# A change to a kernel

A Trainium2 kernel in Tile for eight cores. Each change is traced through the code before it is run; then its result is given, and at the end why.

## The inputs

From the reference program:

~~~python
kernel_name = 'mk_audio_tower_d1_tok_audfeat512_r4_164f15'
~~~

The reference program's inputs, by name, type and shape, before any split over the cores:

~~~text
x: bfloat16 [64, 512, 128]
L0_tok_W0: bfloat16 [128, 1024]
L0_tok_b0: bfloat16 [128]
L0_tok_pos0: bfloat16 [1, 127, 128]
L0_tok_W1: bfloat16 [128, 2048]
L0_tok_b1: bfloat16 [128]
L0_tok_pos1: bfloat16 [1, 63, 128]
L0_tok_W2: bfloat16 [128, 4096]
L0_tok_b2: bfloat16 [128]
L0_tok_pos2: bfloat16 [1, 31, 128]
L0_tok_scale_emb: bfloat16 [3, 128]
L0_attn_W_qkv: bfloat16 [128, 1536]
L0_attn_W_out: bfloat16 [512, 128]
L0_attn_b_out: bfloat16 [128]
L0_ffn_gate_w: bfloat16 [8, 128]
L0_ffn_gate_b: bfloat16 [8]
L0_ffn_sw1: bfloat16 [2, 512, 128]
L0_ffn_sb1: bfloat16 [2, 512]
L0_ffn_sw2: bfloat16 [2, 128, 512]
L0_ffn_sb2: bfloat16 [2, 128]
L0_ffn_rw1: bfloat16 [8, 512, 128]
L0_ffn_rb1: bfloat16 [8, 512]
L0_ffn_rw2: bfloat16 [8, 128, 512]
L0_ffn_rb2: bfloat16 [8, 128]
~~~

## The kernel

This version passes the check below.

~~~python
import numpy as np
import concourse.tile as tile
from concourse import mybir, bass
AX = ("core_a", "core_b", "hbm")
BF = mybir.dt.bfloat16
F32 = mybir.dt.float32
H16 = mybir.dt.float16
ALU = mybir.AluOpType
ACT = mybir.ActivationFunctionType
X = mybir.AxisListType.X
NT = 221
G = 4
GC = 2 * NT
SEG = [(0, 127, 4, 8), (127, 63, 8, 16), (190, 31, 16, 32)]
def input_shard_spec():
    return {"x": (AX, None, None)}
def kernel(tc, ins, outs):
    nc = tc.nc
    out = outs[0]
    PS = bass.MemoryType.PSUM
    from contextlib import ExitStack
    es = ExitStack()
    with es:
        cp = es.enter_context(tc.tile_pool(name="const", bufs=1))
        wk = es.enter_context(tc.tile_pool(name="work", bufs=2))
        zp = es.enter_context(tc.tile_pool(name="zp", bufs=4, space=PS))
        mp = es.enter_context(tc.tile_pool(name="mp", bufs=3, space=PS))
        rp = es.enter_context(tc.tile_pool(name="rp", bufs=1, space=PS))
        ident = nc.inline_tensor(np.eye(128, dtype=np.float32), name="ident_np")
        idb = cp.tile([128, 128], BF, name="idb")
        nc.gpsimd.dma_start(idb[:], ident[:])
        idh = cp.tile([128, 128], H16, name="idh")
        nc.vector.tensor_copy(idh[:], idb[:])
        mhalf = cp.tile([128, 4], F32, name="mhalf")
        nc.vector.memset(mhalf[:], -0.5)
        ones1 = cp.tile([1, 128], BF, name="ones1")
        nc.vector.memset(ones1[:], 1.0)
        xT = cp.tile([128, 1, 4096], BF, name="xT")
        WT = [cp.tile([128, 8 * 2 ** i, 128], BF, name=f"WT{i}") for i in range(3)]
        xf = ins["x"].rearrange("b t f -> (b t) f")
        nc.sync.dma_start_transpose(xT[:, :, 0:2048], xf[0:2048, :])
        for i in range(3):
            nc.sync.dma_start_transpose(WT[i][:], ins[f"L0_tok_W{i}"][:, :])
        xv = xT[:].rearrange("p o (b t) -> p (o b) t", t=512)
        posT = cp.tile([128, NT], F32, name="posT")
        for i, (o, n, s, T) in enumerate(SEG):
            pt = cp.tile([128, 128], BF, name=f"pt{i}")
            nc.gpsimd.dma_start(pt[:n, :], ins[f"L0_tok_pos{i}"][0, :, :])
            bs = cp.tile([128, 2], BF, name=f"bs{i}")
            nc.gpsimd.dma_start(bs[:, 0:1], ins[f"L0_tok_b{i}"][:].rearrange("(d o) -> d o", o=1))
            nc.gpsimd.dma_start(bs[:, 1:2], ins["L0_tok_scale_emb"][i, :].rearrange("(d o) -> d o", o=1))
            ps = mp.tile([128, 512], BF, name="mm")
            nc.tensor.transpose(ps[:, :n], pt[:n, :], idb[:n, :n])
            bsum = wk.tile([128, 1], F32, name="bsum")
            nc.vector.tensor_tensor(bsum[:], bs[:, 0:1], bs[:, 1:2], op=ALU.add)
            nc.vector.tensor_scalar(posT[:, o:o + n], ps[:, :n], bsum[:], None, op0=ALU.add)
        wqkv = cp.tile([128, 1536], BF, name="wqkv")
        nc.gpsimd.dma_start(wqkv[:], ins["L0_attn_W_qkv"][:, :])
        hT = cp.tile([128, 8, 256], H16, name="hT")
        nc.vector.memset(hT[:, :, NT:], 0.0)
        hTok = cp.tile([128, 8, 2, 128], H16, name="hTok")
        h2 = cp.tile([128, 8, 2, 128], F32, name="h2")
        fin = cp.tile([128, 8, 256], BF, name="fin")
        W1T = cp.tile([128, 10, 512], BF, name="W1T")
        W2T = cp.tile([128, 4, 10, 128], BF, name="W2T")
        b1T = cp.tile([128, 40], F32, name="b1T")
        gwT = cp.tile([128, 8], BF, name="gwT")
        gb = cp.tile([128, 8], BF, name="gb")
        sb2 = cp.tile([2, 128], BF, name="sb2")
        ones2 = cp.tile([2, 128], BF, name="ones2")
        rb2 = cp.tile([8, 128], BF, name="rb2")
        def load_ffn():
            nc.sync.dma_start_transpose(W1T[:, 0:2, :].rearrange("p e f -> p (e f)").unsqueeze(1), ins["L0_ffn_sw1"].rearrange("e f d -> (e f) d"))
            nc.sync.dma_start_transpose(W1T[:, 2:10, :].rearrange("p e f -> p (e f)").unsqueeze(1), ins["L0_ffn_rw1"].rearrange("e f d -> (e f) d"))
            nc.sync.dma_start_transpose(W2T[:, :, 0:2, :].rearrange("p c e d -> p c (e d)"), ins["L0_ffn_sw2"].rearrange("e d f -> (e d) f"))
            nc.sync.dma_start_transpose(W2T[:, :, 2:10, :].rearrange("p c e d -> p c (e d)"), ins["L0_ffn_rw2"].rearrange("e d f -> (e d) f"))
            b1n = cp.tile([40, 128], BF, name="b1n")
            nc.scalar.dma_start(b1n[0:8, :], ins["L0_ffn_sb1"].rearrange("e (c p) -> (e c) p", p=128))
            nc.scalar.dma_start(b1n[8:40, :], ins["L0_ffn_rb1"].rearrange("e (c p) -> (e c) p", p=128))
            ps = mp.tile([128, 512], BF, name="mm")
            nc.tensor.transpose(ps[:, :40], b1n[:], idb[:40, :40])
            nc.vector.tensor_copy(b1T[:], ps[:, :40])
            gwn = cp.tile([8, 128], BF, name="gwn")
            nc.scalar.dma_start(gwn[:], ins["L0_ffn_gate_w"][:, :])
            ps = mp.tile([128, 512], BF, name="mm")
            nc.tensor.transpose(ps[:, :8], gwn[:], idb[:8, :8])
            nc.vector.tensor_copy(gwT[:], ps[:, :8])
            nc.scalar.dma_start(gb[:], ins["L0_ffn_gate_b"].rearrange("(o d) -> o d", o=1).to_broadcast([128, 8]))
            nc.scalar.dma_start(sb2[:], ins["L0_ffn_sb2"][:, :])
            nc.vector.memset(ones2[:], 1.0)
            nc.scalar.dma_start(rb2[:], ins["L0_ffn_rb2"][:, :])
        def embed(H, step=4):
            for i, (o, n, s, T) in enumerate(SEG):
                ps = mp.tile([128, 512], F32, name="mm")
                for t in range(T):
                    nc.tensor.matmul(ps[:, :4 * n].rearrange("p (b n) -> p b n", b=4), WT[i][:, t, :],
                                     xv[:, 4 * H:4 * H + 4, t:t + s * (n - 1) + 1:s], start=t == 0, stop=t == T - 1)
                    if t % step == step - 1 and t < T - 1:
                        yield
                for g in range(2):
                    ov = hT[:, 4 * H + 2 * g:4 * H + 2 * g + 2, o:o + n]
                    iv = ps[:, 2 * g * n:2 * (g + 1) * n].rearrange("p (b n) -> p b n", b=2)
                    pv = posT[:, o:o + n].unsqueeze(1).to_broadcast([128, 2, n])
                    nc.vector.tensor_tensor(ov, iv, pv, op=ALU.add)
                yield
        def layernorm(src, dst, tag, n=4):
            st = wk.tile([128, 4, 6], F32, name="st" + tag)
            mv = wk.tile([128, 4, 2], F32, name="mv" + tag)
            for c in range(n):
                nc.vector.bn_stats(st[:, c, :], src[:, c, :])
            for c in range(n):
                nc.vector.bn_aggr(mv[:, c, :], st[:, c, :])
            rs = wk.tile([128, 4], F32, name="rs" + tag)
            nc.gpsimd.tensor_scalar(rs[:, :n], mv[:, :n, 1], 1e-5, None, op0=ALU.add)
            nc.gpsimd.tensor_tensor(rs[:, :n], rs[:, :n], mhalf[:, :n], op=ALU.pow)
            yield
            for c in range(n):
                nc.vector.tensor_scalar(dst[:, c, :], src[:, c, :], mv[:, c, 0:1], rs[:, c:c + 1], op0=ALU.subtract, op1=ALU.mult)
        def run(*gens):
            gens = [list_steps(x) for x in gens]
            pos = [0.0] * len(gens)
            live = [True] * len(gens)
            while any(live):
                k = min((i for i in range(len(gens)) if live[i]), key=lambda i: pos[i])
                try:
                    if len(gens[k]) > 2:
                        with tc.high_priority(offset=gens[k][2]):
                            next(gens[k][0])
                    else:
                        next(gens[k][0])
                    pos[k] += 1.0 / gens[k][1]
                except StopIteration:
                    live[k] = False
        def list_steps(x):
            return x
        def take(it, n):
            for _ in range(n):
                try:
                    yield next(it)
                except StopIteration:
                    return
        run((embed(0, 99), 3))
        wout = cp.tile([128, 4, 128], BF, name="wout")
        nc.gpsimd.dma_start(wout[:], ins["L0_attn_W_out"].rearrange("(c p) d -> p c d", p=128))
        bout = cp.tile([128, 128], BF, name="bout")
        nc.gpsimd.dma_start(bout[:], ins["L0_attn_b_out"].rearrange("(o d) -> o d", o=1).to_broadcast([128, 128]))
        NA = 4
        Abuf = [cp.tile([128, 8, 256], H16, name=f"A{i}") for i in range(NA)]
        for a in Abuf:
            nc.vector.memset(a[:], 0.0)
        k8 = np.arange(1, 9, dtype=np.float32)
        invk_np = nc.inline_tensor(np.tile(1.0 / k8, (128, 4)).astype(np.float32), name="invk_np")
        invk = cp.tile([128, 32], F32, name="invk")
        nc.gpsimd.dma_start(invk[:], invk_np[:])
        rst_np = nc.inline_tensor(np.tile((np.arange(8) != 0).astype(np.float32), (128, 4)), name="rst_np")
        rst = cp.tile([128, 32], F32, name="rst")
        nc.gpsimd.dma_start(rst[:], rst_np[:])
        def const(name, arr, dt):
            t = cp.tile(list(arr.shape), dt, name=name)
            src = nc.inline_tensor(np.ascontiguousarray(arr.astype(np.float32)), name=name + "_np")
            nc.gpsimd.dma_start(t[:], src[:])
            return t
        r128 = np.arange(128)
        tri = const("tri", r128[:, None] < r128[None, :], H16)
        iota16 = const("iota16", np.tile(np.arange(1, 17), (128, 1)), F32)
        hmask = const("hmask", -1.0 * (((r128[:, None] // 16) % 4) == (np.arange(256)[None, :] // 64)).reshape(128, 2, 128), F32)
        k16 = np.arange(16)
        invk16 = const("invk16", np.tile(1.0 / (k16 + 1), (128, 1)), F32)
        rst16 = const("rst16", np.tile(k16 != 0, (128, 1)), F32)
        ones128 = cp.tile([128, 128], H16, name="ones128")
        nc.vector.memset(ones128[:], 1.0)
        errA = cp.tile([128, 8, 16], F32, name="errA")
        errS = cp.tile([128, 8], F32, name="errS")
        c8b = [cp.tile([128, 2, 8, 8], F32, name=f"c8_{i}") for i in range(2)]
        ntb = [cp.tile([128, 2, 8], F32, name=f"nt_{i}") for i in range(2)]
        smb = [cp.tile([128, 2, 8], F32, name=f"sm8_{i}") for i in range(2)]
        for i in range(2):
            nc.gpsimd.memset(c8b[i][:], 0.0)
            nc.gpsimd.memset(ntb[i][:], -1.0)
            nc.gpsimd.memset(smb[i][:], 0.0)
        ebase = cp.tile([128, 32], F32, name="ebase")
        nc.gpsimd.memset(ebase[:], float(np.e))
        qkv = {}
        OTs = {}
        ATd = {}
        IM = (128, NT - 128)
        xnTs = {}
        lastT = [None]
        def tk(t, b0, nb):
            return t[:, b0:b0 + nb].rearrange("p b c d -> p (b c) d")
        def preA(g):
            hg = tk(hTok, 2 * g, 2)
            hTf = hT[:, 2 * g:2 * g + 2].rearrange("p b t -> p (b t)")
            if g == 0:
                pt = mp.tile([128, 512], H16, name="mm")
                for c in range(4):
                    nc.tensor.transpose(pt[:, c * 128:(c + 1) * 128], hTf[:, c * 128:(c + 1) * 128], idh[:])
                nc.scalar.copy(hg.rearrange("p c d -> p (c d)"), pt[:])
            else:
                nc.sync.dma_start_transpose(hg, hTf)
            yield
            xn = wk.tile([128, 4, 128], H16, name="xn")
            yield from layernorm(hg, xn[:], "1")
            nc.gpsimd.tensor_tensor(tk(h2, 2 * g, 2), hg, bout[:].unsqueeze(1).to_broadcast([128, 4, 128]), op=ALU.add)
            xnT = wk.tile([128, 512], H16, name="xnT")
            xnTs[g] = xnT
            if g == 0:
                pt = mp.tile([128, 512], H16, name="mm")
                for c in range(4):
                    nc.tensor.transpose(pt[:, c * 128:(c + 1) * 128], xn[:, c, :], idh[:])
                nc.scalar.copy(xnT[:], pt[:])
            else:
                for c in range(4):
                    lastT[0] = nc.sync.dma_start_transpose(xnT[:, c * 128:(c + 1) * 128].unsqueeze(1), xn[:, c, :])
            yield
        def preB(g):
            xnT = xnTs[g]
            qk = wk.tile([128, 8, GC], H16, name="qk")
            v = wk.tile([128, 2, 2, 512], H16, name="v")
            qkv[g] = (qk, v)
            work = [("q", c, 0) for c in (0, 4, 1, 5, 2, 6, 3, 7)] + [("v", b, jc) for b in range(2) for jc in range(2)]
            for i in range(0, 12, 2):
                for kind, c, jc in work[i:i + 2]:
                    ps = mp.tile([128, 512], F32, name="mm")
                    if kind == "q":
                        nc.tensor.matmul(ps[:, :GC].rearrange("p (b n) -> p b n", b=2), wqkv[:, c * 128:(c + 1) * 128], xnT[:].rearrange("p (b t) -> p b t", b=2)[:, :, :NT], start=True, stop=True)
                        nc.scalar.activation(qk[:, c, :], ps[:, :GC], ACT.Copy, scale=0.125 if c < 4 else 1.0)
                    else:
                        nc.tensor.matmul(ps[:IM[jc], :], xnT[:, c * 256 + jc * 128:c * 256 + jc * 128 + IM[jc]], wqkv[:, 1024:1536], start=True, stop=True)
                        nc.scalar.activation(v[:IM[jc], c, jc, :], ps[:IM[jc], :], ACT.Copy)
                yield
        def s1all():
            zs = {}
            def zmm(q):
                B, r = divmod(q, 4)
                it, quad = divmod(r, 2)
                g, b = divmod(B, 2)
                qk = qkv[g][0]
                im = IM[it]
                z = [zp.tile([128, 512], F32, name="z") for _ in range(2)]
                zs[q] = z
                for hp in range(2):
                    for par in range(2):
                        c = quad * 2 + hp
                        nc.tensor.matmul(z[par][:im, hp * NT:(hp + 1) * NT],
                                         qk[par * 64:par * 64 + 64, c, b * NT + it * 128:b * NT + it * 128 + im],
                                         qk[par * 64:par * 64 + 64, 4 + c, b * NT:(b + 1) * NT], start=True, stop=True)
            zmm(0)
            for q in range(32):
                B, r = divmod(q, 4)
                it, quad = divmod(r, 2)
                im = IM[it]
                A = Abuf[(2 * B + it) % NA]
                c8 = c8b[B % 2]
                nt = ntb[B % 2]
                sm8 = smb[B % 2]
                z = zs.pop(q)
                if q < 31:
                    zmm(q + 1)
                for par in range(2):
                    for hp in range(2):
                        nc.vector.max(c8[:im, it, quad * 4 + hp * 2 + par, :], z[par][:im, hp * NT:(hp + 1) * NT])
                    if par == 0:
                        yield
                q4 = slice(quad * 4, quad * 4 + 4)
                cs = wk.tile([128, 4, 8], F32, name="cs")
                csf = cs[:im].rearrange("p a b -> p (a b)")
                nc.vector.tensor_tensor_scan(csf, rst[:im], c8[:im, it, q4, :].rearrange("p a b -> p (a b)"), 0.0, op0=ALU.mult, op1=ALU.add)
                nc.vector.scalar_tensor_tensor(csf, csf, -1.0, invk[:im], op0=ALU.add, op1=ALU.mult)
                nc.vector.tensor_reduce(nt[:im, it, q4], cs[:im], axis=X, op=ALU.max, negate=True)
                yield
                for par in range(2):
                    for hp in range(2):
                        hh = quad * 4 + hp * 2 + par
                        nc.scalar.activation(A[:im, hh, :NT], z[par][:im, hp * NT:(hp + 1) * NT], ACT.Relu, bias=nt[:im, it, hh:hh + 1], accum_out=sm8[:im, it, hh:hh + 1])
                    if par == 0:
                        yield
                if quad == 1:
                    AT = wk.tile([128, 16, 128], H16, name="AT", bufs=4)
                    ir = 128 if it == 0 else 96
                    nc.sync.dma_start_transpose(AT[:, :, :ir], A[:ir].rearrange("p h j -> p (h j)"))
                    ATd.setdefault(B, []).append(AT)
                yield
        def s2(B):
            g, b = divmod(B, 2)
            qk, v = qkv[g]
            A2 = [Abuf[(2 * B + it) % NA] for it in range(2)]
            c8 = c8b[B % 2]
            nt = ntb[B % 2]
            fl = wk.tile([128, 2, 8], H16, name="fl")
            nc.vector.tensor_scalar(fl[:], smb[B % 2][:], 1.0001, None, op0=ALU.is_gt)
            pr_ = rp.tile([128, 512], F32, name="mm")
            nc.tensor.matmul(pr_[:, 0:8], tri[:], fl[:, 0, :], start=True, stop=True)
            nc.tensor.matmul(pr_[:, 8:16], tri[:], fl[:, 1, :], start=True, stop=False)
            nc.tensor.matmul(pr_[:, 8:16], ones128[:], fl[:, 0, :], start=False, stop=True)
            yield
            sid = errA[:, B]
            nc.vector.scalar_tensor_tensor(sid, pr_[:, 0:16], 1.0, fl[:].rearrange("p a b -> p (a b)"), op0=ALU.add, op1=ALU.mult)
            Pc = wk.tile([128, 16, 16], H16, name="Pc")
            nc.vector.tensor_tensor(Pc[:], iota16[:].unsqueeze(1).to_broadcast([128, 16, 16]), sid.unsqueeze(2).to_broadcast([128, 16, 16]), op=ALU.is_equal)
            yield
            pT = rp.tile([128, 512], H16, name="mm")
            for it in range(2):
                nc.tensor.transpose(pT[:, it * 128:(it + 1) * 128], Pc[:, it * 8:(it + 1) * 8, :].rearrange("p h x -> p (h x)"), idh[:])
            yield
            PT = wk.tile([128, 256], H16, name="PT")
            nc.scalar.copy(PT[:], pT[:, :256])
            pq = rp.tile([128, 512], F32, name="mm")
            for jc in range(2):
                for hh in range(8):
                    for it in range(2):
                        nc.tensor.matmul(pq[:, jc * 128 + hh * 16:jc * 128 + hh * 16 + 16], A2[it][:IM[it], hh, jc * 128:(jc + 1) * 128], Pc[:IM[it], it * 8 + hh, :],
                                         start=it == 0, stop=it == 1)
            yield
            Rq = wk.tile([128, 256], H16, name="Rq")
            nc.vector.tensor_copy(Rq[:], pq[:, :256])
            yield
            R = rp.tile([128, 512], H16, name="mm")
            for jc in range(2):
                nc.tensor.transpose(R[:, jc * 128:(jc + 1) * 128], Rq[:, jc * 128:(jc + 1) * 128], idh[:])
            yield
            c16 = wk.tile([128, 16], F32, name="c16")
            z2 = wk.tile([128, NT], F32, name="z2")
            nc.vector.max(c16[:, 0:8], R[:, :NT])
            nc.vector.match_replace(z2[:], c16[:, 0:8], R[:, :NT], -1e30)
            nc.vector.max(c16[:, 8:16], z2[:])
            yield
            cs2 = wk.tile([128, 16], F32, name="cs2")
            nc.vector.tensor_tensor_scan(cs2[:], rst16[:], c16[:], 0.0, op0=ALU.mult, op1=ALU.add)
            nc.vector.scalar_tensor_tensor(cs2[:], cs2[:], -1.0, invk16[:], op0=ALU.add, op1=ALU.mult)
            delta = wk.tile([128, 1], F32, name="delta")
            nc.vector.tensor_reduce(delta[:], cs2[:], axis=X, op=ALU.max)
            nc.vector.tensor_scalar(delta[:], delta[:], 0.0, None, op0=ALU.max)
            nc.vector.tensor_tensor(errS[:, B:B + 1], c16[:, 15:16], delta[:], op=ALU.subtract)
            Rm = wk.tile([128, 256], H16, name="Rm")
            nc.vector.tensor_scalar(Rm[:, :NT], R[:, :NT], delta[:], None, op0=ALU.min)
            yield
            pR = rp.tile([128, 512], H16, name="mm")
            for jc in range(2):
                nc.tensor.transpose(pR[:IM[jc], jc * 128:(jc + 1) * 128], Rm[:, jc * 128:jc * 128 + IM[jc]], idh[:])
            yield
            RT = wk.tile([128, 256], H16, name="RT")
            nc.scalar.copy(RT[:, :128], pR[:, :128])
            nc.scalar.copy(RT[:IM[1], 128:], pR[:IM[1], 128:256])
            yield
            pO = rp.tile([128, 512], F32, name="mm")
            for jc in range(2):
                for blk in range(4):
                    nc.tensor.matmul(pO[blk * 32:blk * 32 + 32, :128], RT[:IM[jc], jc * 128 + blk * 32:jc * 128 + blk * 32 + 32], v[:IM[jc], b, jc, blk * 128:(blk + 1) * 128],
                                     start=jc == 0, stop=jc == 1, skip_group_check=True, tile_position=(0, blk * 32))
            yield
            Oc = wk.tile([128, 2, 128], H16, name="Oc")
            nc.vector.tensor_tensor(Oc[:], pO[:, :128].unsqueeze(1).to_broadcast([128, 2, 128]), hmask[:], op=ALU.mult)
            yield
            ATs = ATd[B]
            OT = wk.tile([128, 4, NT], H16, name="OT")
            for p2 in range(2):
                ps = mp.tile([128, 512], F32, name="mm")
                for pp in range(2):
                    pr = p2 * 2 + pp
                    nc.tensor.matmul(ps[:, pp * NT:(pp + 1) * NT], Oc[p2 * 64:p2 * 64 + 64, pp, :], PT[p2 * 64:p2 * 64 + 64, :NT], start=True, stop=False, skip_group_check=True, tile_position=(p2 * 64, 0))
                    for it in range(2):
                        im = IM[it]
                        for jc in range(2):
                            jn = IM[jc]
                            for par in range(2):
                                h = pr * 2 + par
                                nc.tensor.matmul(ps[par * 64:par * 64 + 64, pp * NT + it * 128:pp * NT + it * 128 + im],
                                                 v[:jn, b, jc, h * 64:(h + 1) * 64], ATs[it][:jn, h * 2 + jc, :im],
                                                 start=False, stop=jc == 1, skip_group_check=True)
                yield
                nc.vector.tensor_copy(OT[:, p2 * 2:p2 * 2 + 2, :], ps[:, :2 * NT].rearrange("p (a n) -> p a n", a=2))
            ps = mp.tile([128, 512], F32, name="mm")
            outproj(ps, OT)
            yield
            for c in range(2):
                nc.vector.tensor_tensor(h2[:IM[c], B, c], ps[:IM[c], c * 128:(c + 1) * 128], h2[:IM[c], B, c], op=ALU.add)
        def outproj(ps, OT):
            for c in range(2):
                for k in range(4):
                    nc.tensor.matmul(ps[:IM[c], c * 128:(c + 1) * 128], OT[:, k, c * 128:c * 128 + IM[c]], wout[:, k, :], start=k == 0, stop=k == 3)
        heads = {}
        def head(key, src, nb):
            nC = 2 * nb
            xn = wk.tile([128, 4, 128], H16, name="xn2")
            yield from layernorm(src, xn[:], "2", nC)
            yield
            pt = mp.tile([128, 512], H16, name="mm")
            for c in range(nC):
                nc.tensor.transpose(pt[:, c * 128:(c + 1) * 128], xn[:, c, :], idh[:])
            yield
            xT2 = wk.tile([128, 512], H16, name="xT2")
            nc.vector.tensor_copy(xT2[:, :nC * 128], pt[:, :nC * 128])
            yield
            pg = mp.tile([128, 512], F32, name="mm")
            for c in range(nC):
                nc.tensor.matmul(pg[:, c * 8:(c + 1) * 8], xT2[:, c * 128:(c + 1) * 128], gwT[:], start=True, stop=True)
            yield
            lg = wk.tile([128, nC, 8], F32, name="lg" + str(nb))
            nc.vector.tensor_tensor(lg[:], pg[:, :nC * 8].rearrange("p (c e) -> p c e", e=8), gb[:].unsqueeze(1).to_broadcast([128, nC, 8]), op=ALU.add)
            m8 = wk.tile([128, nC, 8], F32, name="m8" + str(nb))
            for c in range(nC):
                nc.vector.max(m8[:, c, :], lg[:, c, :])
            ex = wk.tile([128, nC, 8], F32, name="ex" + str(nb))
            nc.vector.tensor_tensor(ex[:], lg[:], m8[:, :, 0:1].to_broadcast([128, nC, 8]), op=ALU.subtract)
            nc.scalar.activation(ex[:], ex[:], ACT.Tanh, scale=0.5)
            yield
            den = wk.tile([128, nC, 8], F32, name="den" + str(nb))
            nc.vector.tensor_scalar(den[:], ex[:], -1.0, 1.0, op0=ALU.mult, op1=ALU.add)
            nc.vector.reciprocal(den[:], den[:])
            nc.vector.scalar_tensor_tensor(ex[:], ex[:], 1.0, den[:], op0=ALU.add, op1=ALU.mult)
            sm = wk.tile([128, nC], F32, name="sm" + str(nb))
            nc.vector.tensor_reduce(sm[:], ex[:], axis=X, op=ALU.add)
            nc.vector.reciprocal(sm[:], sm[:])
            mk = wk.tile([128, nC, 8], F32, name="mk" + str(nb))
            nc.vector.tensor_tensor(mk[:], lg[:], m8[:, :, 1:2].to_broadcast([128, nC, 8]), op=ALU.is_ge)
            nc.vector.tensor_tensor(ex[:], ex[:], mk[:], op=ALU.mult)
            cwt = wk.tile([128, nC, 8], F32, name="cwt" + str(nb))
            nc.vector.tensor_tensor(cwt[:], ex[:], sm[:].unsqueeze(2).to_broadcast([128, nC, 8]), op=ALU.mult)
            cwb = wk.tile([128, nC, 8], BF, name="cwb" + str(nb))
            nc.vector.tensor_copy(cwb[:], cwt[:])
            yield
            pcw = mp.tile([128, 512], BF, name="mm")
            for c in range(nC):
                nc.tensor.transpose(pcw[:8, c * 128:(c + 1) * 128], cwb[:, c, :], idb[:])
            yield
            cwT = wk.tile([8, 512], BF, name="cwT")
            nc.vector.tensor_copy(cwT[:, :nC * 128], pcw[:8, :nC * 128])
            heads[key] = (xT2, cwt, cwT)
            yield
        def body(key, h2g, fing, nb, wide):
            xT2, cwt, cwT = heads[key]
            nC = 2 * nb
            xv2 = xT2[:, :nb * 256].rearrange("p (b t) -> p b t", b=nb)[:, :, :NT]
            acc = wk.tile([128, 4, 128], F32, name="acc")
            hrs = {}
            pend = []
            def w1(e, half):
                if half == 0:
                    hrs[e] = wk.tile([128, 4, GC], H16, name="hr", bufs=3)
                hr = hrs[e]
                for c in (2 * half, 2 * half + 1):
                    ps = (zp if wide[0] else mp).tile([128, 512], F32, name="z" if wide[0] else "mm")
                    nc.tensor.matmul(ps[:, :nb * NT].rearrange("p (b n) -> p b n", b=nb), W1T[:, e, c * 128:(c + 1) * 128], xv2, start=True, stop=True)
                    nc.scalar.activation(hr[:, c, :nb * NT], ps[:, :nb * NT], ACT.Gelu, bias=b1T[:, e * 4 + c:e * 4 + c + 1])
            def w2(ps, es_, cs):
                for c in cs:
                    cm = IM[c % 2]
                    o = ps[:cm, c * 128:(c + 1) * 128]
                    first = True
                    if es_[0] == 0:
                        nc.tensor.matmul(o, ones2[:, :cm], sb2[:], start=True, stop=False)
                        nc.tensor.matmul(o, cwT[:, c * 128:c * 128 + cm], rb2[:], start=False, stop=False)
                        first = False
                    for ee in es_:
                        for k in range(4):
                            nc.tensor.matmul(o, hrs[ee][:, k, c // 2 * NT + c % 2 * 128:c // 2 * NT + c % 2 * 128 + cm], W2T[:, k, ee, :], start=first, stop=(ee == es_[-1] and k == 3))
                            first = False
            def comb(ps, e):
                if e == 1:
                    pv = ps[:].rearrange("p (b c d) -> p b c d", c=2, d=128)
                    av = acc[:].rearrange("p (b c) d -> p b c d", c=2)
                    hv = h2g.rearrange("p (b c) d -> p b c d", c=2)
                    for c in range(2):
                        nc.vector.tensor_tensor(av[:IM[c], :nb, c], pv[:IM[c], :nb, c], hv[:IM[c], :, c], op=ALU.add)
                else:
                    for c in range(nC):
                        cm = IM[c % 2]
                        dst = acc[:cm, c, :] if e < 9 else fing[:cm, c // 2, c % 2 * 128:c % 2 * 128 + 128]
                        nc.vector.scalar_tensor_tensor(dst, ps[:cm, c * 128:(c + 1) * 128], cwt[:cm, c, e - 2:e - 1], acc[:cm, c, :], op0=ALU.mult, op1=ALU.add)
            ps = None
            for e in range(11):
                if ps is not None:
                    comb(ps, e - 2)
                    ps = None
                if e < 10:
                    w1(e, 0)
                    yield
                    w1(e, 1)
                if e >= 2:
                    ps = mp.tile([128, 512], F32, name="mm")
                    w2(ps, [0, 1] if e == 2 else [e - 1], range(nC))
                yield
            comb(ps, 9)
        nc.gpsimd.memset(fin[:, :, 128:], 0.0)
        run((preA(0), 3))
        run((preB(0), 7))
        nc.sync.dma_start_transpose(xT[:, :, 2048:], xf[2048:, :])
        E1 = embed(1)
        def drain(gen):
            for _ in gen:
                pass
        def slow():
            invf = wk.tile([128, 224], F32, name="invf", bufs=1)
            inv_np = nc.inline_tensor(np.tile(1.0 / np.arange(1, 225), (128, 1)).astype(np.float32), name="invf_np")
            nc.sync.dma_start(invf[:], inv_np[:])
            with tc.For_i(0, G, 1) as gi:
                hg = hTok[:, bass.ds(gi * 2, 2)].rearrange("p b c d -> p (b c) d")
                h2g = h2[:, bass.ds(gi * 2, 2)].rearrange("p b c d -> p (b c) d")
                fing = fin[:, bass.ds(gi * 2, 2)]
                xn = wk.tile([128, 4, 128], H16, name="xn")
                drain(layernorm(hg, xn[:], "1"))
                nc.gpsimd.tensor_tensor(h2g, hg, bout[:].unsqueeze(1).to_broadcast([128, 4, 128]), op=ALU.add)
                xnT = wk.tile([128, 512], H16, name="xnT")
                pt = mp.tile([128, 512], H16, name="mm")
                for c in range(4):
                    nc.tensor.transpose(pt[:, c * 128:(c + 1) * 128], xn[:, c, :], idh[:])
                nc.scalar.copy(xnT[:], pt[:])
                xnTs["s"] = xnT
                drain(preB("s"))
                qk, v = qkv["s"]
                for b in range(2):
                    OT = wk.tile([128, 4, NT], H16, name="OT")
                    ATs = []
                    for it in range(2):
                        im = IM[it]
                        zc = wk.tile([128, 8, 256], F32, name="zc", tag="every")
                        cf = wk.tile([128, 8, 256], F32, name="cf", tag="every")
                        def zquad(quad):
                            z = [zp.tile([128, 512], F32, name="z") for _ in range(2)]
                            for hp in range(2):
                                for par in range(2):
                                    c = quad * 2 + hp
                                    nc.tensor.matmul(z[par][:im, hp * NT:(hp + 1) * NT],
                                                     qk[par * 64:par * 64 + 64, c, b * NT + it * 128:b * NT + it * 128 + im],
                                                     qk[par * 64:par * 64 + 64, 4 + c, b * NT:(b + 1) * NT], start=True, stop=True)
                            return z
                        for quad in range(2):
                            z = zquad(quad)
                            for hp in range(2):
                                for par in range(2):
                                    nc.scalar.copy(zc[:im, quad * 4 + hp * 2 + par, :NT], z[par][:im, hp * NT:(hp + 1) * NT])
                        with tc.For_i(0, 28, 1) as r:
                            for h in range(8):
                                m = wk.tile([128, 8], F32, name="m8s")
                                nc.vector.max(m[:im], zc[:im, h, :NT])
                                nc.vector.match_replace(zc[:im, h, :NT], m[:im], zc[:im, h, :NT], -1e30)
                                nc.vector.tensor_copy(cf[:im, h, bass.ds(r * 8, 8)], m[:im])
                        ntf = wk.tile([128, 8], F32, name="ntf")
                        for h in range(8):
                            nc.vector.tensor_tensor_scan(cf[:im, h, :224], ones128[:im, 0:1].to_broadcast([im, 224]), cf[:im, h, :224], 0.0, op0=ALU.mult, op1=ALU.add)
                            nc.vector.scalar_tensor_tensor(cf[:im, h, :224], cf[:im, h, :224], -1.0, invf[:im], op0=ALU.add, op1=ALU.mult)
                        nc.vector.tensor_reduce(ntf[:im], cf[:im, :, :224], axis=X, op=ALU.max, negate=True)
                        A = Abuf[it]
                        for quad in range(2):
                            z = zquad(quad)
                            for h in range(4):
                                hh = quad * 4 + h
                                nc.scalar.activation(A[:im, hh, :NT], z[h % 2][:im, h // 2 * NT:(h // 2 + 1) * NT], ACT.Relu, bias=ntf[:im, hh:hh + 1])
                        AT = wk.tile([128, 16, 128], H16, name="AT", bufs=4)
                        ATs.append(AT)
                        for q in range(4):
                            pt = mp.tile([128, 512], H16, name="mm")
                            for j in range(4):
                                hj = q * 4 + j
                                nc.tensor.transpose(pt[:, j * 128:j * 128 + im], A[:im, hj // 2, hj % 2 * 128:hj % 2 * 128 + 128], idh[:im, :im])
                            nc.vector.tensor_copy(AT[:, q * 4:q * 4 + 4, :im], pt[:].rearrange("p (a i) -> p a i", a=4)[:, :, :im])
                    for p2 in range(2):
                        ps = mp.tile([128, 512], F32, name="mm")
                        for pp in range(2):
                            pr = p2 * 2 + pp
                            for it in range(2):
                                im = IM[it]
                                for jc in range(2):
                                    jn = IM[jc]
                                    for par in range(2):
                                        h = pr * 2 + par
                                        nc.tensor.matmul(ps[par * 64:par * 64 + 64, pp * NT + it * 128:pp * NT + it * 128 + im],
                                                         v[:jn, b, jc, h * 64:(h + 1) * 64], ATs[it][:jn, h * 2 + jc, :im],
                                                         start=jc == 0, stop=jc == 1, skip_group_check=True)
                        nc.vector.tensor_copy(OT[:, p2 * 2:p2 * 2 + 2, :], ps[:, :2 * NT].rearrange("p (a n) -> p a n", a=2))
                    ps = mp.tile([128, 512], F32, name="mm")
                    outproj(ps, OT)
                    for c in range(2):
                        nc.vector.tensor_tensor(h2g[:IM[c], 2 * b + c], ps[:IM[c], c * 128:(c + 1) * 128], h2g[:IM[c], 2 * b + c], op=ALU.add)
                drain(head("s", h2g, 2))
                drain(body("s", h2g, fing, 2, [True]))
        if True:
            S1 = s1all()
            W = [False]
            U = [(0, 2), (2, 2), (4, 2), (6, 1), (7, 1)]
            F = {}
            def hd(u):
                b0, nb = U[u]
                yield from head(u, tk(h2, b0, nb), nb)
                F[u] = body(u, tk(h2, b0, nb), fin[:, b0:b0 + nb], nb, W)
            def chain(*gens):
                for x in gens:
                    yield from x() if callable(x) else x
            for k in range(9):
                jobs = []
                if k == 8:
                    W[0] = True
                if k < 8:
                    jobs.append((take(S1, 16), 16))
                if k >= 1:
                    jobs.append((s2(k - 1), 17))
                if k == 0:
                    def late():
                        for _ in range(4):
                            yield
                        yield from preA(1)
                    jobs.append((late(), 7))
                if k <= 1:
                    jobs.append((take(E1, 7 + 99 * k), 7))
                if k % 2 == 0 and 2 <= k <= 4:
                    jobs.append((preA((k + 2) // 2), 3))
                if k % 2 == 1 and k < 7:
                    jobs.append((preB((k + 1) // 2), 9))
                if k in (3, 5, 7):
                    f = (k - 3) // 2
                    jobs.append((chain(hd(f), lambda f=f: take(F[f], 8 if k == 7 else 5)), 17 if k == 7 else 14))
                if k in (4, 6):
                    jobs.append((take(F[(k - 4) // 2], 11), 11))
                if k in (5, 7):
                    jobs.append((F[(k - 5) // 2], 7))
                if k == 8:
                    jobs.append((F[2], 14))
                    jobs.append((chain(hd(3), lambda: take(F[3], 3)), 14))
                run(*jobs)
                if k == 0:
                    with tc.issue_after(lastT[0].ins):
                        load_ffn()
            run((hd(4), 9), (F[3], 18))
            run((F[4], 21))
        eb = wk.tile([128, 2], F32, name="eb")
        nc.vector.tensor_reduce(eb[:, 0:1], errA[:].rearrange("p a b -> p (a b)"), axis=X, op=ALU.max)
        nc.vector.tensor_scalar(eb[:, 0:1], eb[:, 0:1], 16.5, None, op0=ALU.is_gt)
        nc.vector.tensor_reduce(eb[:, 1:2], errS[:], axis=X, op=ALU.max)
        ebh = wk.tile([128, 1], H16, name="ebh")
        nc.vector.scalar_tensor_tensor(ebh[:], eb[:, 1:2], 0.0, eb[:, 0:1], op0=ALU.is_gt, op1=ALU.max)
        pe_ = mp.tile([128, 512], F32, name="mm")
        nc.tensor.matmul(pe_[:, 0:1], ones128[:], ebh[:], start=True, stop=True)
        nc.vector.tensor_copy(fin[96:128, 7, 128:129], pe_[96:128, 0:1])
        ov = out.rearrange("(r b) t d -> r (b t) d", r=8)
        def publish(u):
            b0, nb = U[u]
            every = wk.tile([128, 8, nb * 256], BF, name=f"every{nb}", tag="every")
            with tc.collective(replica_groups=[list(range(8))], shared_outs=[every[:]], sems=1) as cc:
                inc = cc.remote_dma_broadcast_einops(every[:], fin[:, b0:b0 + nb].rearrange("p b f -> p (b f)"), remote_sem=cc.sems[0], repeat="R p f -> S p R f")
                cc.wait_inc(cc.sems[0], inc, acquire=[every[:]])
            for c in range(2 * nb):
                cm = IM[c % 2]
                r0 = (b0 + c // 2) * NT + c % 2 * 128
                nc.sync.dma_start(ov[:, r0:r0 + cm, :].rearrange("r p d -> p r d"), every[:cm, :, c * 128:(c + 1) * 128])
            return every
        for u in range(len(U)):
            every = publish(u)
        fmax = wk.tile([128, 1], F32, name="fmax")
        nc.vector.tensor_reduce(fmax[96:128], every[96:128, :, 128], axis=X, op=ALU.max)
        ei = wk.tile([128, 1], mybir.dt.int32, name="ei")
        nc.vector.tensor_copy(ei[96:128], fmax[96:128])
        flag = nc.values_load(ei[96:97, 0:1], min_val=0, max_val=128)
        with tc.If(flag > 0):
            slow()
            for u in range(len(U)):
                publish(u)
~~~

## The check

Each version is built for the chip and then run in the instruction-level simulator with its race detector on. The run must end, and the outputs must be finite and agree with the reference within bounds. A version can fail by a data race, a semaphore race, a deadlock, NaN or inf, wrong values, a read of memory that it has not written, or a refusal by the build. The simulator fills memory that was never written with NaN and refuses most reads of bytes that still belong to an earlier tile. Tile gives a tile its slot at its first write; tiles of one tag take their slots in the order in which the code first writes them, while other ready work may be reordered; a deadlock over slots is found when the kernel is built.

## Change 1, to the kernel above

~~~diff
--- before.py
+++ after.py
@@ -437,7 +437,7 @@
             pend = []
             def w1(e, half):
                 if half == 0:
-                    hrs[e] = wk.tile([128, 4, GC], H16, name="hr", bufs=3)
+                    hrs[e] = wk.tile([128, 4, GC], H16, name="hr", bufs=5)
                 hr = hrs[e]
                 for c in (2 * half, 2 * half + 1):
                     ps = (zp if wide[0] else mp).tile([128, 512], F32, name="z" if wide[0] else "mm")
@@ -479,7 +479,15 @@
                     w1(e, 1)
                 if e >= 2:
                     ps = mp.tile([128, 512], F32, name="mm")
-                    w2(ps, [0, 1] if e == 2 else [e - 1], range(nC))
+                    if e == 2:
+                        for c in range(nC):
+                            yield
+                            w2(ps, [0, 1], [c])
+                    else:
+                        yield
+                        w2(ps, [e - 1], range(nC // 2))
+                        yield
+                        w2(ps, [e - 1], range(nC // 2, nC))
                 yield
             comb(ps, 9)
         nc.gpsimd.memset(fin[:, :, 128:], 0.0)
@@ -609,19 +617,19 @@
                     jobs.append((preB((k + 1) // 2), 9))
                 if k in (3, 5, 7):
                     f = (k - 3) // 2
-                    jobs.append((chain(hd(f), lambda f=f: take(F[f], 8 if k == 7 else 5)), 17 if k == 7 else 14))
+                    jobs.append((chain(hd(f), lambda f=f: take(F[f], 16 if k == 7 else 8)), 25 if k == 7 else 17))
                 if k in (4, 6):
-                    jobs.append((take(F[(k - 4) // 2], 11), 11))
+                    jobs.append((take(F[(k - 4) // 2], 21), 21))
                 if k in (5, 7):
-                    jobs.append((F[(k - 5) // 2], 7))
+                    jobs.append((F[(k - 5) // 2], 14))
                 if k == 8:
-                    jobs.append((F[2], 14))
-                    jobs.append((chain(hd(3), lambda: take(F[3], 3)), 14))
+                    jobs.append((F[2], 26))
+                    jobs.append((chain(hd(3), lambda: take(F[3], 5)), 16))
                 run(*jobs)
                 if k == 0:
                     with tc.issue_after(lastT[0].ins):
                         load_ffn()
-            run((hd(4), 9), (F[3], 18))
+            run((hd(4), 9), (F[3], 35))
             run((F[4], 21))
         eb = wk.tile([128, 2], F32, name="eb")
         nc.vector.tensor_reduce(eb[:, 0:1], errA[:].rearrange("p a b -> p (a b)"), axis=X, op=ALU.max)
~~~

### Trace

1. The diff, hunk by hunk.
 - `hr` goes from `bufs=3` to `bufs=5`. This touches tag `hr` in pool `work`, shape [128, 4, 442] fp16.
 - In `body`, the tile `ps` (tag `mm`, pool `mp`, three PSUM banks) used to be filled by one `w2` call. It is now filled one `c` at a time for `e == 2`, and in two halves for other `e >= 2`, with a `yield` before each part.
 - The `take` counts and `run` weights change: 5/8 become 8/16, 11 becomes 21, 3 becomes 5. The weights are now 17/25, 21, 14, 26, 16 and 35.

2. Space. One `hr` slot is 4·442·2 = 3536 bytes, padded to 3552, so the growth is 7104 bytes. Does the total still fit?
 - The `const` pool: `xT` 8192, `WT` 14336, `wqkv` 3072, `hT`+`hTok`+`h2`+`fin` 20480, `W1T`+`W2T` 20480, `Abuf` 16384. The small tiles are about 9280, giving about 92224.
 - The `work` pool: `qk` 14144, `v` 8192, `AT` 16384, tag `every` 16384, `hr` 17760, `acc` 4096, `OT` 3584. The rest is about 23424, giving about 103968.
 - The sum is about 196192 bytes. The Trainium skill's SBUF page leaves about 208 KiB, 212992 bytes, after the descriptor scratch. About 16 KiB remain, so it fits.

3. Coverage of the split. For nC = 4 and `e == 2`, c = 0, 1, 2, 3 each call `w2(ps, [0, 1], [c])`. The test `es_[0] == 0` holds each time, so both bias matmuls run once per column block, the first with `start=True`. For `e = 3`, `range(2)` then `range(2, 4)`. For nC = 2, `range(1)` then `range(1, 2)`. At `e = 10` the list is `[9]`. No block is missed or doubled, so the sums are the old sums.

4. Accumulation bits. `ps` is one bank with up to four groups in it, and each group's `start` clears the whole bank's written-bits on its quadrants. Can a clear land inside an open group? The `yield` stands before each `w2` call, and the `c` loop inside `w2` runs all `ee` and `k` of one `c` before the next. A cut never falls inside a group, and the Trainium skill's PSUM page says that only bits are cleared, not data. Matmuls that other generators issue between the parts go to other live tiles, which are other banks. This closes.

5. Yield counts. With nC = 4: e=0 gives 2, e=1 gives 2, e=2 gives 1+4+1 = 6, e=3..9 give 4 each = 28, and e=10 gives 3. The total is 41. With nC = 2 it is 39.
 - F[0]: 8 at k=3, 21 at k=4 (29 in all), then 12 more and the last `comb` at k=5 under weight 14.
 - F[1] does the same at k=5, 6, 7.
 - F[2]: 16 at k=7, 25 at k=8.
 - F[3]: 5 at k=8, 34 in the next run.
 - F[4] runs to its end.
 `run` continues until every generator stops, so a weight sets pace only. Every body reaches `comb(ps, 9)` and thus writes `fin` before `publish`.

6. Producers before consumers. `hd(0)` at k=3 reads `h2` blocks 0 and 1, finished by `s2(0)` and `s2(1)` at k=1 and 2. `hd(2)` at k=7 needs blocks 4 and 5, done at k=5 and 6. `hd(3)` needs block 6, done at k=7. `hd(4)` needs block 7, done at k=8. `F[u]` is set before `take(F[f], ...)`, because the lambda is called only after `hd(f)` ends. This is intact.

7. Slots of `hr`. How many are live in code order? At `e == 2`, `hrs[0]` and `hrs[1]` are read until c = 3 while `hrs[2]` is already written: three. At later `e` it is `hrs[e-1]` and `hrs[e]`: two.
 - At k=5, F[0] starts inside e=7 (yield 29 is after the first half of `w2`), holding `hrs[6]` and `hrs[7]`. F[1] takes 8 yields: e=0, e=1, both halves of `w1(2)`, then c = 0 and c = 1. It holds three. The sum is at most 5.
 - At k=7, F[1]'s tail holds two and F[2] at most three: 5.
 - At k=8, F[2] resumes after `w1(4, 1)` with two, and F[3] stops after `w1(2, 0)` with three: 5.
 - The final runs have one body at a time.
 Five slots suffice in code order, so an activation into `hr` never waits on a read that comes later in the code.

8. Slots of `mm` in `mp`. The new `yield`s leave `ps` open for four suspensions at e=2 and two at later e; its slot is taken at the first `w2` write. At k=5, F[0]'s `ps`, F[1]'s (or the head's) tile and `s2`'s `ps` can all be open, and `w1` may then ask for a fourth. Is that a cycle? The fourth tile's first write waits for any one of the three to be released. What those three still need:
 - a body's `ps` needs its remaining `w2` matmuls, which read `hrs` entries written earlier in the code, `cwT`, `rb2`, `W2T`; then `comb`, which reads `cwt`, `acc` and `h2g`;
 - `s2`'s `ps` needs only its copy into `OT`, or the add into `h2`;
 - the head's `pt`, `pg` and `pcw` need a copy or add into `xT2`, `lg`, `cwT`.
 None of these reads the fourth tile or any later `mm` tile. Other ready work may be ordered ahead of the blocked write, so a slot comes free.

9. Could those finishing instructions be blocked on another tag? `acc` has two slots, and in code order only F[1] with F[2] holds both; F[4] starts `acc` after F[3] ends. `xT2` and `cwT` have two: `hd(2)` comes after F[0] is finished in k=5, `hd(3)` after F[1] in k=7, `hd(4)` after F[2] in k=8. `OT` has one user at a time. `hr` is settled in step 7. No cycle is closed.

10. The suspension across a `run` boundary. F[1] leaves k=5 with c = 2 and c = 3 unwritten; `comb` at the top of e=3 reads `ps` only after the c=3 part in code order, so no unwritten column is read. Rows above `IM[1]` = 93 are skipped by `cm` on both sides. At k=8, `W[0] = True` moves `w1` to `zp` after S1's last step at k=7, so `zp` has no other user.

11. The slow path drains `body("s", ...)`; the yields do nothing there and three `hr` tiles live at once fit five. No semaphore, DMA or engine choice changed, and each operand keeps its old form.

12. Weighing. The riskiest new thing is the `mm` slot held open over several yields with only three banks. What closes it is that the pending `w2` and `comb` depend only on earlier code, with `bufs=5` covering the 3+2 live `hr` tiles. Some risk remains in how the build orders blocked slots. The forecast is that the version passes.

Verdict before the run: it passes the check (chance of passing: 86 in 100).

### Result

The version passed the check.

## Why change 1 passed

A near version deadlocked:

~~~text
concourse.bass_interp.DeadlockException: Deadlock detected!
Tile hr_2917 (needed by I-2920, InstActivation from kernel.py::445) is waiting for a slot of tag 'hr' (without tag= or offset=, a tile's tag is its name) of pool 'work' (bufs=3); all of that tag's slots are held by hr_2731, hr_2874, hr_2882.
Tile mm_2930 (needed by I-2931, InstMatmult from kernel.py::444) is waiting for a slot of tag 'mm' (without tag= or offset=, a tile's tag is its name) of pool 'mp' (bufs=3); all of that tag's slots are held by mm_2918, mm_2921, mm_2927.
[cut]
~~~

From that version to this one:

~~~diff
--- before.py
+++ after.py
@@ -438,5 +438,5 @@
             def w1(e, half):
                 if half == 0:
-                    hrs[e] = wk.tile([128, 4, GC], H16, name="hr", bufs=3)
+                    hrs[e] = wk.tile([128, 4, GC], H16, name="hr", bufs=5)
                 hr = hrs[e]
                 for c in (2 * half, 2 * half + 1):
~~~

The place that could most easily break is the `hr` ring while two bodies overlap. At k=7, F[1] reaches `w1(9, 0)` at position 5/14, just before F[2]'s first `w1` at 9/25. F[1]'s hrs[8] is read until its second `w2` half, at 8/14. F[2] opens hrs[0], hrs[1] and hrs[2] at 9/25, 11/25 and 13/25. Five tiles are then live in code order, and `bufs=5` holds exactly five.

With `bufs=3`, the message shows the cycle; it does not name the bodies, but ids and positions make this pairing likely. The holders hr_2731, hr_2874 and hr_2882 fit F[1]'s hrs[8] and hrs[9] and F[2]'s hrs[0]; hr_2917 fits F[2]'s hrs[1]. Its Gelu, I-2920, cannot write, so mm_2918 and mm_2921 stay held. mm_2927 fits the next half of `w1`, and mm_2930 is the fourth. F[1]'s `ps`, whose `w2([8])` would free hrs[8], is first written at 7/14, after that half at 12/25, so it stands behind mm_2930 in the same tag.

The rule comes from the check's text: tiles of one tag take slots in code order. In the earlier kernel F[0] issued its last `w2` at 4/7, before F[1]'s first `w1` at 9/14, so these bodies' `hr` uses did not overlap at k=5. At k=7, F[2]'s first `w1` at 9/17 did come before F[1]'s last `w2` at 4/7, but F[2]'s second `hr` tile, at 11/17, came after it. There only F[1]'s hrs[9] and F[2]'s hrs[0] were live together, so three slots sufficed for this pair at k=7.

On a chip. No chip run of this version is shown, and a pass in the simulator leaves that open.

The trace in hindsight. The forecast was right, and step 7 decided it: up to 3+2 live `hr` tiles against five slots. One count there is too high. For k=8, "F[3] stops after `w1(2, 0)` with three: 5" adds states of different moments: F[2]'s last read of hrs[8] is at 21/26 and F[3]'s third tile at 13/16, so the peak is 4. The k=5 bound "at most 5" holds, but the peak there is also 4. Only k=7 reaches 5, so the verdict stands.

Recounted and correct: 41 and 39 yields, the 7104-byte growth and the 196192-byte total. Step 8 is sound only because step 7 removes the `hr` wait; the near version shows `hr` and `mm` blocking each other. The result settles the ordering doubt left in step 12 for this build.

To carry over. When added yields or changed weights make two generators overlap, place their steps on one time line and count the live tiles of each shared tag. Then check whether a release needs a tile that comes later in the code on another full tag.
